# A change to a kernel

A Trainium2 kernel in raw Bass. Each change is traced through the code before it is run; then its result is given, and at the end why.

## The inputs

From the reference program:

~~~python
kernel_name = 'mk_xattn_seq_d1_seqx_r4_0c7efa'
~~~

The reference program's inputs, by name, type and shape:

~~~text
x: float32 [32, 100, 320]
ctx_768: float32 [32, 361, 192]
L0_xattn_n1_g: float32 [320]
L0_xattn_n1_b: float32 [320]
L0_xattn_q1: float32 [320, 320]
L0_xattn_k1: float32 [320, 320]
L0_xattn_v1: float32 [320, 320]
L0_xattn_o1_w: float32 [320, 320]
L0_xattn_o1_b: float32 [320]
L0_xattn_n2_g: float32 [320]
L0_xattn_n2_b: float32 [320]
L0_xattn_q2: float32 [320, 320]
L0_xattn_k2: float32 [192, 320]
L0_xattn_v2: float32 [192, 320]
L0_xattn_o2_w: float32 [320, 320]
L0_xattn_o2_b: float32 [320]
L0_xattn_n3_g: float32 [320]
L0_xattn_n3_b: float32 [320]
L0_xattn_ff_w1: float32 [320, 2560]
L0_xattn_ff_b1: float32 [2560]
L0_xattn_ff_w2: float32 [1280, 320]
L0_xattn_ff_b2: float32 [320]
~~~

## The kernel

This version passes the check below. Parts that the changes do not touch are left out, as marked.

~~~python
from contextlib import ExitStack
import concourse.bass as bass
from concourse import mybir
F32 = mybir.dt.float32
F32R = mybir.dt.float32r
BF16 = mybir.dt.bfloat16
ALU = mybir.AluOpType
ACT = mybir.ActivationFunctionType
AX_X = mybir.AxisListType.X
B, N, D = 32, 100, 320
H, DH = 20, 16
J, C = 361, 192
FF = 1280
EPS = 1e-5
SCALE = DH ** -0.5
P = 128
U = 2
NT = B // U
SL = 6
KS = SL * DH
KM = KS + 3
# ... lines 22 to 29 stand in the diff
HC = H // QH
XB = [(0, 3), (3, HC)]
STEPS = {"first": [(None, 0)], "body": [(0, 1), (1, 0)], "last": [(0, 1), (1, None)]}
NW = 3
# ... lines 34 to 50 stand in the diff
def pv_jobs(x, s):
    return ([] if s is None else [(1, s, g) for g in range(G)]) + ([] if x is None else [(2, x, g) for g in range(G)])
class Plan:
    def __init__(self, name):
        def over(jobs):
            return [job for x, s in STEPS[name] for job in jobs(x, s)]
        self.name = name
        self.work, self.score, self.exp, self.pv = over(work_jobs), over(score_jobs), over(exp_jobs), over(pv_jobs)
        self.work_at = {job: (i % NW, i // NW) for i, job in enumerate(self.work)}
        self.score_at = {job: (i % 2, i // 2) for i, job in enumerate(self.score)}
        self.exp_at = {job: i for i, job in enumerate(self.exp)}
    def on_work(self, k):
        return sum(1 for b, _ in self.work_at.values() if b == k)
    def ahead(self, of_self, u):
        return int(self.name == "body" and of_self and u == 0)
    def pv_before(self, job):
        i = self.exp_at[job] - NPT
        return self.pv.index(self.exp[i][:3]) + 1 if i >= 0 else 0
FIRST, BODY, LAST = Plan("first"), Plan("body"), Plan("last")
class When:
    def __init__(self, plan, t, ahead=0):
# ... lines 72 to 77 stand in the diff
    return [(0, P, 0, w[0:P]), (0, 64, 1, w[P:C]), (64, P, 1, w[P:C])]
def build(nc, x, ctxT, n1_g, n1_b, q1, k1, v1, o1_w, o1_b, n2_g, n2_b, q2, k2, v2, o2_w, o2_b,
          n3_g, n3_b, ff_w1, ff_b1, ff_w2, ff_b2, out):
    x2_dram = nc.dram_tensor("x2_dram", [B * N, D], F32).ap()
    attention_phase(nc, x, ctxT, n1_g, n1_b, (q1, k1, v1), o1_w, o1_b, n2_g, n2_b, q2, k2, v2, o2_w, o2_b,
                    x2_dram.rearrange("(b n) d -> b n d", n=N))
    feed_forward_phase(nc, x2_dram, n3_g, n3_b, ff_w1, ff_b1, ff_w2, ff_b2, out.rearrange("b n d -> (b n) d"))
def attention_phase(nc, x, ctxT, n1_g, n1_b, qkv1, o1_w, o1_b, n2_g, n2_b, q2, k2, v2, o2_w, o2_b, x2_dram):
    with ExitStack() as ctx:
        def sb(name, shape, dt=F32):
            return ctx.enter_context(nc.sbuf_tensor(name, shape, dt))
        names = {"q1": (qkv1[0], 3), "k1": (qkv1[1], 3), "v1": (qkv1[2], 3), "kc": (k2, 2), "vc": (v2, 2),
                 "o1": (o1_w, 3), "q2": (q2, 3), "o2": (o2_w, 3)}
        whi = {k: sb(f"w_{k}_hi", [P, kt, D], F32R) for k, (_, kt) in names.items()}
# ... lines 92 to 135 left out
        xin = two("xin", [N, D])
        x1 = two("x1", [N, D])
# ... lines 138 to 157 left out
        vc = two("vc", [JT[2][1], 3, H, D1])
# ... lines 159 to 168 left out
        score = [ctx.enter_context(nc.psum_tensor(f"score{i}", [P, 512], F32)) for i in range(2)]
# ... lines 170 to 172 left out
        def sem(name, per, first=0):
            s = ctx.enter_context(nc.semaphore(name))
            PER[s], START[s] = per, first
            return s
        def shared(name, count):
            s = sem(name, count(BODY), 1)
            BEFORE[s] = count(FIRST)
# ... lines 180 to 183 left out
        def sem2(name, per, first=0):
            return [sem(f"{name}{u}", per, first) for u in range(U)]
        x_landed, ctx_landed, x2_stored = sem2("x_landed", 16), sem2("ctx_landed", 48), sem2("x2_stored", 16, 16)
        ones_set = sem("ones_set", 0)
        stats_made = sem2("stats_made", 2)
        h_made = sem2("h_made", 2)
        lo_made = sem2("lo_made", 4, 4)
        rest_q_made, rest_k_made, rest_c_made = sem2("rest_q_made", 2, 2), sem2("rest_k_made", 1, 1), sem2("rest_c_made", 3, 3)
        qT_made = sem2("qT_made", 4, 4)
        max_made = sem2("max_made", G + H, G + H)
        mT_made = sem2("mT_made", 4, 4)
        o_normed = sem2("o_normed", 4, 4)
        x1_made, x2_made = sem2("x1_made", 1, 1), sem2("x2_made", 1, 1)
# ... lines 197 to 203 left out
        pv_copied = sem2("pv_copied", 2, 2)
        v_made, vc_made = sem2("v_made", 1, 1), sem2("vc_made", 3, 3)
        kT_made = sem2("kT_made", 2, 2)
        kcT_made = sem2("kcT_made", H // 2, H // 2)
        probs_made = shared("probs_made", lambda plan: len(plan.exp))
        work_ready = [shared(f"work_ready{k}", lambda plan: plan.on_work(k)) for k in range(NW)]
        score_ready = [shared(f"score_ready{k}", lambda plan: len(plan.score) // 2) for k in range(2)]
        exp_ready = [shared(f"exp_ready{k}", lambda plan: len(plan.exp) // 2) for k in range(2)]
        pv_made = shared("pv_made", lambda plan: len(plan.pv))
        dve_step = shared("dve_step", lambda plan: DVE_STEPS[plan.name])
        pool_step = shared("pool_step", lambda plan: POOL_STEPS[plan.name])
        def at(w, s, n):
            if s not in BEFORE:
                return w.t * PER[s] + (w.ahead * PER[s] + START[s] + n)
            if w.plan is FIRST:
                return START[s] + n
            return w.t * PER[s] + (START[s] + BEFORE[s] + n)
        def emptied(w, job, back=0):
            kind, u, i = job
            s, n = {
                "h1": (lo_made[u], 1), "o1t": (lo_made[u], 2), "h2": (lo_made[u], 3), "o2t": (lo_made[u], 4),
                "q1": (rest_q_made[u], 1), "q2": (rest_q_made[u], 2), "k1": (rest_k_made[u], 1),
                "v1": (v_made[u], 1), "kc": (rest_c_made[u], i + 1), "vc": (vc_made[u], i + 1),
                "q1t": (qT_made[u], i + 1), "q2t": (qT_made[u], i + 3), "k1t": (kT_made[u], i + 1),
                "kct": (kcT_made[u], i + 1), "m1t": (mT_made[u], i + 1), "m2t": (mT_made[u], i + 3),
                "o1x": (o_normed[u], i + 1), "o2x": (o_normed[u], i + 3),
                "o1": (x1_made[u], 1), "o2": (x2_made[u], 1),
            }[kind]
            plan = BODY if back else w.plan
            return s, at(When(w.plan, w.t, plan.ahead(kind not in OF_CROSS, u) - back), s, n)
        def wbank(w, job):
            return work[w.plan.work_at[job][0]]
        def wbank16(w, job):
            return wbank(w, job)[:, :].bitcast(BF16)
        def filled(w, job):
            k, n = w.plan.work_at[job]
            return work_ready[k], at(w, work_ready[k], n + 1)
        def q_slots(stack, part):
            return {0: stack[:, :, 0:4:3, :], 1: stack[:, :, 1:5:3, :], 2: stack[:, :, 2, :],
                    "last": stack[:, :, 5, :]}[part]
# ... lines 244 to 251 left out
        def _(sp):
            def load(b, u):
                sp.dma_start(xin[u][:], x[b]).then_inc(x_landed[u], 16)
# ... lines 255 to 263 left out
            with sp.Fori(0, NT - 1) as t:
                now = When(BODY, t)
                for u in range(U):
# ... lines 267 to 269 left out
                    sp.wait_ge(h_made[u], at(now, h_made[u], 1))
                    load(t * U + (U + u), u)
                for u in range(U):
                    sp.wait_ge(x2_made[u], at(now, x2_made[u], 1))
                    sp.dma_start(x2_dram[t * U + u], x2[u][:]).then_inc(x2_stored[u], 16)
            now = When(LAST, NT - 1)
            for u in range(U):
                sp.wait_ge(x2_made[u], at(now, x2_made[u], 1))
# ... lines 278 to 281 left out
        def _(pe):
            filling = [0]
            def fill(w, job):
                assert w.plan.work[filling[0]] == job, (w.plan.work[filling[0]], job)
                filling[0] = (filling[0] + 1) % len(w.plan.work)
                k, n = w.plan.work_at[job]
                if n:
                    pe.wait_ge(*emptied(w, w.plan.work[(n - 1) * NW + k]))
                elif w.plan is not FIRST:
                    pe.wait_ge(*emptied(w, BODY.work[(BODY.on_work(k) - 1) * NW + k], back=1))
            def done(w, ins, job):
                ins.then_inc(work_ready[w.plan.work_at[job][0]], 1)
            def transpose_features(w, job, u):
                fill(w, job)
                for k in range(3):
                    mm = pe.transpose(wbank(w, job)[:, k * N:(k + 1) * N], h[u][:, k * P:(k + 1) * P], identf[0:N, 0:N])
                done(w, mm, job)
            def project(w, job, u, weight, n):
                fill(w, job)
                dst, a, b = wbank(w, job)[0:N, 0:D], t_hi[u], t_lo[u]
                pe.wait_ge(hi_made[u], at(w, hi_made[u], n))
                pe.matmul(dst, a[:, 0, :], whi[weight][:, 0, :], start=True, stop=False)
                pe.matmul(dst, a[:, 0, :], wlo[weight][:, 0, :], start=False, stop=False)
                pe.matmul(dst, a[:, 1, :], whi[weight][:, 1, :], start=False, stop=False)
                pe.matmul(dst, a[:, 1, :], wlo[weight][:, 1, :], start=False, stop=False)
                pe.wait_ge(lo_made[u], at(w, lo_made[u], n))
                pe.matmul(dst, b[:, 0, :], whi[weight][:, 0, :], start=False, stop=False)
                pe.matmul(dst, b[:, 1, :], whi[weight][:, 1, :], start=False, stop=False)
                pe.matmul(dst, a[:, 2, :], whi[weight][:, 2, :], start=False, stop=False)
                done(w, pe.matmul(dst, a[:, 2, :], wlo[weight][:, 2, :], start=False, stop=True), job)
            def project_context(w, u, i):
                pe.wait_ge(ctx_split[u], at(w, ctx_split[u], 1))
                j0, n = JT[i]
                hi0, lo0, last = ctx_hi[:, 0, j0:j0 + n], ctx_lo[:, j0:j0 + n], ctx_hi[:, 1, j0:j0 + n]
                for weight in ("kc", "vc"):
# ... lines 317 to 322 left out
                    pe.matmul(dst, last, whi[weight][:, 1, :], start=False, stop=False)
                    done(w, pe.matmul(dst, last, wlo[weight][:, 1, :], start=False, stop=True), job)
# ... lines 325 to 332 left out
            def transpose_context_stack(w, u, i):
                job = ("kct", u, i)
# ... lines 335 to 340 left out
            def score_bank(w, job):
                n, back, plan = w.plan.score.index(job) - 2, 0, w.plan
                if n < 0:
                    if plan is FIRST:
                        return
                    n, back, plan = n + len(BODY.score), 1, BODY
                a, u, i = plan.score[n]
                before = When(w.plan, w.t, plan.ahead(a == 1, u) - back)
                pe.wait_ge(max_made[u], at(before, max_made[u], (a - 1) * G + i + 1))
            def self_scores(w, u, g):
                k = w.plan.score_at[1, u, g][0]
                score_bank(w, (1, u, g))
                for i in range(HG):
                    hd = g * HG + i
                    mm = pe.matmul(score[k][0:N, i * N:(i + 1) * N], qT[u][0:KS, hd, :], kT[u][0:KS, hd, :],
                                   start=True, stop=True)
                mm.then_inc(score_ready[k], 1)
            def cross_scores(w, u, hd):
                k = w.plan.score_at[2, u, hd][0]
# ... lines 360 to 372 left out
            def scores_for_exp(w, a, u, g, jt):
                e = w.plan.exp_at[a, u, g, jt]
                pe.wait_ge(probs_made, at(w, probs_made, max(e - 1, 0)))
                pe.wait_ge(mT_made[u], at(w, mT_made[u], (a - 1) * 2 + (g * HG + HG - 1) // HB + 1))
                j0, n = JT[jt] if a == 2 else (0, N)
                keys = kcT if a == 2 else kT
                for i in range(HG):
                    hd = g * HG + i
                    mm = pe.matmul(expin[e % 2][0:n, i * N:(i + 1) * N], keys[u][:, hd, j0:j0 + n],
                                   qT[u][:, hd, :], start=True, stop=True)
                mm.then_inc(exp_ready[e % 2], 1)
            def times_v(w, a, u, g):
# ... lines 385 to 390 left out
                pe.wait_ge(probs_made, at(w, probs_made, w.plan.exp_at[a, u, g, tiles[-1]] + 1))
                for some in (range(QH), range(QH, HG)):
                    for jt in tiles:
                        for i in some:
                            hd = g * HG + i
                            n = JT[jt][1] if a == 2 else N
                            v = vc[u][0:n, jt, hd, :] if a == 2 else vs[u][:, hd, :]
                            p0, c0 = 32 * (hd % QH), N * (hd // QH)
                            mm = pe.matmul(attn[p0:p0 + D1, c0:c0 + N], v,
                                           probs[w.plan.exp_at[a, u, g, jt] % NPT][0:n, i * N:(i + 1) * N],
                                           start=(jt == 0), stop=(jt == tiles[-1]))
                mm.then_inc(pv_made, 1)
            def transpose_outputs(w, a, u):
                pe.wait_ge(pv_copied[u], at(w, pv_copied[u], a))
                for i, (c0, c1) in enumerate(XB):
                    job = (f"o{a}x", u, i)
                    fill(w, job)
                    for c in range(c0, c1):
                        mm = pe.transpose(wbank(w, job)[0:N, (c - c0) * P:(c - c0 + 1) * P], pv[u][:, c * N:(c + 1) * N],
                                          identf[:])
                    done(w, mm, job)
            def step(now, x, then, s):
                def cross(first, end):
                    for hd in range(first, end if x is not None else first):
                        cross_scores(now, x, hd)
                def context_stacks(first, end):
# ... lines 417 to 494 stand in the diff
                        pe.wait_ge(pv_copied[s], at(then, pv_copied[s], 1))
# ... lines 496 to 529 stand in the diff
                    pe.wait_ge(stack_q_made[s], at(then, stack_q_made[s], 2))
                    transpose_stack(then, "q2t", s, stack_q[s])
                if x is not None:
                    project(now, ("o2", x, 0), x, "o2", 4)
            start(pe, *work_ready, *score_ready, *exp_ready, pv_made)
            pe.wait_ge(ones_set, 3 * U + 1)
            for m in moments(FIRST, 0):
                step(*m)
            for job in FIRST.work[-NW:]:
                pe.wait_ge(*emptied(When(FIRST, 0), job))
            with pe.Fori(0, NT - 1) as t:
                for m in moments(BODY, t):
                    step(*m)
            for m in moments(LAST, NT - 1):
                step(*m)
        @block.vector
        def _(dve):
# ... lines 547 to 551 left out
            def centre(w, u, a, src):
                link(w, nc.vector.bn_stats(stats[u][:], src[:]))
                nc.vector.memset(spacer[0:1, :], 0.0)
                nc.vector.bn_aggr(mv[u][:], stats[u][:]).then_inc(stats_made[u], 1)
                dve.wait_ge(stats_made[u], at(w, stats_made[u], a))
                link(w, nc.vector.scalar_tensor_tensor(out=centred[u][:], in0=src[:], scalar=mv[u][:, 0:1],
                                                       in1=vec[f"n{a}_g"][:], op0=ALU.subtract, op1=ALU.mult))
            def normalise(w, u, a):
                b = vec[f"n{a}_b"]
                dve.wait_ge(rstd_made[u], at(w, rstd_made[u], a))
                nc.vector.scalar_tensor_tensor(out=h[u][:, D:D + 64], in0=centred[u][:, 2 * P:D], scalar=rstd[u][:],
                                               in1=b[:, 2 * P:D], op0=ALU.mult, op1=ALU.add)
                nc.vector.scalar_tensor_tensor(out=h[u][:, 0:D], in0=centred[u][:], scalar=rstd[u][:],
                                               in1=b[:], op0=ALU.mult, op1=ALU.add).then_inc(h_made[u], 1)
            def lows(w, job, u, n):
                dve.wait_ge(hi_made[u], at(w, hi_made[u], n))
                v = wbank(w, job)[:, 0:3 * N].rearrange("p (k n) -> p k n", k=3)
                nc.vector.tensor_tensor(t_hi[u][64:P, 2, :], v[64:P, 2, :], t_hi[u][64:P, 2, :].bitcast(F32),
                                        ALU.subtract)
                nc.vector.tensor_tensor(t_lo[u][:], v[:, 0:2, :], t_hi[u][:, 0:2, :].bitcast(F32),
                                        ALU.subtract).then_inc(lo_made[u], 1)
            def rest(w, job, n, first, dst, made):
                nc.vector.tensor_tensor(heads(dst[:]), heads(wbank(w, job)[0:n, 0:D]), first,
                                        ALU.subtract).then_inc(made, 1)
            def rest_q_of(w, kind, u, n):
                dve.wait_ge(p0_q_made[u], at(w, p0_q_made[u], n))
                rest(w, (kind, u, 0), N, stack_q[u][:, :, 0, :], rest_q[u], rest_q_made[u])
            def rest_c_of(w, u, i):
                dve.wait_ge(p0_c_made[u], at(w, p0_c_made[u], i + 1))
                rest(w, ("kc", u, i), JT[i][1], stack_c[i][:, :, 0, :], rest_c[i], rest_c_made[u])
            def copy_q(w, kind, u):
                for i in range(2):
                    job = (kind, u, i)
                    dve.wait_ge(*filled(w, job))
                    nc.vector.tensor_copy(qT[u][0:KS, i * HB:(i + 1) * HB, :],
                                          wbank16(w, job)[0:KS, 0:HB * N].rearrange("p (h n) -> p h n", h=HB))\
                        .then_inc(qT_made[u], 1)
# ... lines 589 to 595 left out
            def maxima(w, a, u, i):
                k, n = w.plan.score_at[a, u, i]
                dve.wait_ge(score_ready[k], at(w, score_ready[k], n + 1))
                if a == 1:
                    dst, src = neg_max[u][:, i * HG:(i + 1) * HG], \
                        score[k][0:N, 0:HG * N].rearrange("p (h j) -> p h j", h=HG)
                else:
                    dst, src = neg_max[u][:, i:i + 1], score[k][0:N, 0:J]
                nc.vector.tensor_reduce(dst, src, AX_X, ALU.max, negate=True).then_inc(max_made[u], 1)
            def divide(w, a, u):
                for i, (c0, c1) in enumerate(XB):
                    job = (f"o{a}x", u, i)
                    dve.wait_ge(*filled(w, job))
                    h0, h1 = c0 * QH, c1 * QH
                    o = wbank(w, job)[0:N, 0:(c1 - c0) * P].rearrange("p (h d) -> p h d", d=32)
                    link(w, nc.vector.reciprocal(rden[u][:, h0:h1].unsqueeze(2), o[:, :, DH:D1]))
                    r = rden[u][:, h0:h1].unsqueeze(2).broadcast_to([N, h1 - h0, DH])
                    if h1 == H:
                        nc.vector.tensor_tensor(heads(h[u][:, D:D + 64]), o[:, 16 - h0:, 0:DH], r[:, 16 - h0:, :],
                                                ALU.mult)
                    nc.vector.tensor_tensor(heads(h[u][:, h0 * DH:h1 * DH]), o[:, :, 0:DH], r,
                                            ALU.mult).then_inc(o_normed[u], 1)
            def add_residual(w, a, u, dst, made):
                job = (f"o{a}", u, 0)
                dve.wait_ge(*filled(w, job))
                dve.wait_ge(xres_made[u], at(w, xres_made[u], a))
                nc.vector.tensor_tensor(dst[:], wbank(w, job)[0:N, 0:D], xres[u][:], ALU.add).then_inc(made, 1)
            def step(now, x, then, s):
                def cross_maxima(first, end):
# ... lines 625 to 667 stand in the diff
                if s is not None:
                    divide(then, 1, s)
                    lows(then, ("o1t", s, 0), s, 2)
                    add_residual(then, 1, s, x1[s], x1_made[s])
                    dve.wait_ge(x1_made[s], at(then, x1_made[s], 1))
# ... lines 673 to 682 stand in the diff
                    dve.wait_ge(x2_stored[x], at(now, x2_stored[x], 0))
                    add_residual(now, 2, x, x2[x], x2_made[x])
            start(dve, dve_step, *lo_made, *rest_q_made, *rest_k_made, *rest_c_made, *qT_made, *max_made, *mT_made,
                  *o_normed, *x1_made, *x2_made)
            nc.vector.memset(attn[:, :], 0.0).then_inc(ones_set, 1)
            for u in range(U):
                nc.vector.memset(kT[u][KS:KM, :, :], 1.0).then_inc(ones_set, 1)
# ... lines 690 to 695 stand in the diff
            links[0] = 0
            with dve.Fori(0, NT - 1) as t:
                for m in moments(BODY, t):
                    step(*m)
            assert links[0] == DVE_STEPS["body"], links
            links[0] = 0
            for m in moments(LAST, NT - 1):
                step(*m)
        @block.scalar
        def _(act):
            def high(w, job, u):
                act.wait_ge(*filled(w, job))
                nc.scalar.copy(t_hi[u][:], wbank(w, job)[:, 0:3 * N].rearrange("p (k n) -> p k n", k=3))\
                    .then_inc(hi_made[u], 1)
            def first_q(w, kind, u):
                job = (kind, u, 0)
                act.wait_ge(*filled(w, job))
                src = wbank(w, job)[0:N, 0:D]
                nc.scalar.copy(q_slots(stack_q[u], "last"), heads(src))
                nc.scalar.copy(q_slots(stack_q[u], 0), repeated(src, N, 2)).then_inc(p0_q_made[u], 1)
# ... lines 716 to 721 left out
            def context_parts(w, u, i):
                n = JT[i][1]
                first_k(w, ("kc", u, i), n, stack_c[i], p0_c_made[u])
                copy_v(w, ("vc", u, i), n, vc[u][0:n, i], vc_made[u])
            def exponentials(w, a, u, g, jt):
                e = w.plan.exp_at[a, u, g, jt]
                n = JT[jt][1] if a == 2 else N
                act.wait_ge(exp_ready[e % 2], at(w, exp_ready[e % 2], e // 2 + 1))
                act.wait_ge(pv_made, at(w, pv_made, w.plan.pv_before((a, u, g, jt))))
                nc.scalar.activation(probs[e % NPT][0:n, :], expin[e % 2][0:n, 0:HG * N], ACT.Exp,
                                     scale=SCALE).then_inc(probs_made, 1)
            def copy_product(w, a, u):
                act.wait_ge(pv_made, at(w, pv_made, w.plan.pv.index((a, u, G - 1)) + 1))
                nc.scalar.copy(pv[u][:], attn[:, 0:HC * N]).then_inc(pv_copied[u], 1)
            def copy_k(w, u):
                for i in range(2):
                    job = ("k1t", u, i)
                    act.wait_ge(*filled(w, job))
                    nc.scalar.copy(kT[u][0:KS, i * HB:(i + 1) * HB, :],
                                   wbank16(w, job)[0:KS, 0:HB * N].rearrange("p (h n) -> p h n", h=HB))\
                        .then_inc(kT_made[u], 1)
            def copy_context(w, u, i):
                job = ("kct", u, i)
                act.wait_ge(*filled(w, job))
                nc.scalar.copy(kcT[u][0:KS, 2 * i:2 * i + 2, 0:J],
                               wbank16(w, job)[0:KS, 0:2 * JP].rearrange("p (h j) -> p h j", h=2)[:, :, 0:J])\
                    .then_inc(kcT_made[u], 1)
            def step(now, x, then, s):
                def cross_exponentials(*tiles):
                    for g, jt in tiles if x is not None else ():
                        exponentials(now, 2, x, g, jt)
                def context_copies(first, end):
# ... lines 754 to 791 stand in the diff
                    copy_product(now, 2, x)
                context_copies(9, 10)
                if x is not None:
                    high(now, ("o2t", x, 0), x)
            start(act, probs_made, *pv_copied, *v_made, *vc_made, *kT_made, *kcT_made)
            for m in moments(FIRST, 0):
                step(*m)
            with act.Fori(0, NT - 1) as t:
                for m in moments(BODY, t):
                    step(*m)
            for m in moments(LAST, NT - 1):
                step(*m)
        @block.gpsimd
        def _(pool):
# ... lines 806 to 810 left out
            def inverse_deviation(w, u, a):
                pool.wait_ge(stats_made[u], at(w, stats_made[u], a))
                link(w, nc.gpsimd.tensor_tensor(var_eps[u][:], mv[u][:, 1:2], eps[0:N, :], ALU.add))
                nc.gpsimd.tensor_tensor(rstd[u][:], var_eps[u][:], neg_half[0:N, :], ALU.pow)\
                    .then_inc(rstd_made[u], 1)
            def residual(w, u, a, src):
                nc.gpsimd.tensor_tensor(xres[u][:], src[:], vec[f"o{a}_b"][:], ALU.add).then_inc(xres_made[u], 1)
            def split_context(w, after, u):
                pool.wait_ge(ctx_landed[u], at(after, ctx_landed[u], 48))
                link(w, nc.gpsimd.tensor_tensor(ctx_hi[:], ctx_raw[u][:], one[:].unsqueeze(2).broadcast_to([P, 2, J]),
                                                ALU.mult))
                link(w, nc.gpsimd.tensor_tensor(ctx_hi[64:P, 1, :], ctx_raw[u][64:P, 1, :],
                                                ctx_hi[64:P, 1, :].bitcast(F32), ALU.subtract))
                nc.gpsimd.tensor_tensor(ctx_lo[:], ctx_raw[u][:, 0, :], ctx_hi[:, 0, :].bitcast(F32),
                                        ALU.subtract).then_inc(ctx_split[u], 1)
# ... lines 826 to 831 left out
            def more_parts_q(w, u, n):
                pool.wait_ge(rest_q_made[u], at(w, rest_q_made[u], n))
                more_parts(w, q_slots, stack_q[u], rest_q[u], N, stack_q_made[u])
            def more_parts_c(w, u, i):
                pool.wait_ge(rest_c_made[u], at(w, rest_c_made[u], i + 1))
                more_parts(w, k_slots, stack_c[i], rest_c[i], JT[i][1], stack_c_made[u])
            def split_maxima(w, a, u, i):
                pool.wait_ge(max_made[u], at(w, max_made[u], (i + 1) * 2 if a == 1 else G + (i + 1) * HB))
                c = slice(i * HB, (i + 1) * HB)
                ones = one[0:N, :].broadcast_to([N, HB])
                m, r, parts = neg_max[u][:, c], max_rest[u][:, c], max_parts[u][:, c, :]
                link(w, nc.gpsimd.tensor_tensor(parts[:, :, 0], m, ones, ALU.mult))
                link(w, nc.gpsimd.tensor_tensor(r, m, parts[:, :, 0], ALU.subtract))
                link(w, nc.gpsimd.tensor_tensor(parts[:, :, 1], r, ones, ALU.mult))
# ... lines 846 to 877 stand in the diff
            assert links[0] == POOL_STEPS["first"], links
            links[0] = 0
            with pool.Fori(0, NT - 1) as t:
                for m in moments(BODY, t):
                    step(*m)
            assert links[0] == POOL_STEPS["body"], links
            links[0] = 0
            for m in moments(LAST, NT - 1):
                step(*m)
def make_identity(nc, pool, ident, step):
    nc.gpsimd.memset(ident[:], 0.0).then_inc(step, 1)
    pool.wait_ge(step, 1)
    nc.gpsimd.affine_select(out=ident[:], in_=ident[:], compare_op=ALU.not_equal, fill=1.0, base=0,
# ... lines 891 to 896 left out
def feed_forward_phase(nc, x2, n3_g, n3_b, ff_w1, ff_b1, ff_w2, ff_b2, out):
    with ExitStack() as ctx:
# ... lines 899 to 981 left out
        def sem(name, per, first=0):
            s = ctx.enter_context(nc.semaphore(name))
            PER[s], START[s] = per, first
# ... lines 985 to 988 left out
        def at(t, s, n):
            assert n > 0 or START[s] > 0, s
            return t * PER[s] + (START[s] + n)
# ... lines 992 to 994 left out
        stats_made, h_made, lo_made, hidden_made, y_made = (
# ... lines 996 to 1004 left out
        def _(sp):
# ... lines 1006 to 1013 left out
            with sp.Fori(0, NF - 1) as t:
                for i in range(TT):
                    sp.wait_ge(h_made, at(t, h_made, i + 1))
# ... lines 1017 to 1025 left out
        def _(pe):
            start(pe, turned)
            with pe.Fori(0, NF) as t:
                for i in range(TT):
                    pe.wait_ge(lo_made, at(t, lo_made, max(i - 1, 0)))
                    pe.wait_ge(h_made, at(t, h_made, i + 1))
# ... lines 1032 to 1060 left out
        def _(dve):
# ... lines 1062 to 1074 left out
            with dve.Fori(0, NF) as t:
# ... lines 1076 to 1080 left out
                for i in range(TT):
# ... lines 1082 to 1089 left out
                    nc.vector.scalar_tensor_tensor(out=hb[:, 0:D], in0=centred[i % 2][:], scalar=rstd[i][:],
                                                   in1=vec["b"][:], op0=ALU.mult, op1=ALU.add).then_inc(h_made, 1)
# ... lines 1092 to 1156 left out
_WEIGHTS = ["n1_g", "n1_b", "q1", "k1", "v1", "o1_w", "o1_b", "n2_g", "n2_b", "q2", "k2", "v2", "o2_w", "o2_b",
# ... lines 1158 to 1173 left out
~~~

## The check

Each version is built for the chip and then run in the instruction-level simulator with its race detector on. The run must end, and the outputs must be finite and agree with the reference within bounds. A version can fail by a data race, a semaphore race, a deadlock, NaN or inf, wrong values, a read of memory that it has not written, or a refusal by the build. The simulator fills memory that was never written with NaN and refuses most reads of bytes that still belong to an earlier tile. The race detector takes semaphore waits and drains, with what follows from them, as order. Queue order serves between TensorE's matmuls and transposes, except in the row-tile case below; on another engine it does not order a compute instruction's write after an earlier compute instruction's read, whatever the distance. It also counts as data races, when nothing orders them, two engines on one PSUM bank and 32-partition quadrant, reads included; two matmuls from different row tiles of one tiling mode into one bank and quadrant; and two Pool instructions in which different Q7 cores both read or both write the same 16 partitions, the cores being counted from each operand's start partition. A wait on an engine's compute instruction covers its earlier compute instructions. Most reads of SBUF or PSUM bytes last written under another tensor's name are refused, padding included.

## Change 1, to the kernel above

~~~diff
--- before.py
+++ after.py
@@ -22,8 +22,8 @@
 JT = [(0, 120), (120, 120), (240, 121)]
 JP = 362
 G, HG = 4, 5
-DVE_STEPS = {"first": 6, "body": 16, "last": 10}
-POOL_STEPS = {"first": 18, "body": 44, "last": 26}
+DVE_STEPS = {"first": 8, "body": 16, "last": 8}
+POOL_STEPS = {"first": 19, "body": 44, "last": 25}
 HB = 10
 D1 = DH + 1
 QH = 4
@@ -34,17 +34,17 @@
 NPT = 6
 OF_CROSS = ("m2t", "o2x", "o2t", "o2")
 def work_jobs(x, s):
-    order = [("kc", 0), ("vc", 0), ("h1", 0), ("kc", 1), ("vc", 1), ("q1", 0), ("k1", 0), ("v1", 0),
-             ("kc", 2), ("vc", 2), ("q1t", 0), ("q1t", 1), ("k1t", 0), ("k1t", 1), ("kct", 0), ("kct", 1),
-             ("m1t", 0), ("m1t", 1), ("m2t", 0), ("m2t", 1), ("kct", 2), ("kct", 3), ("o1x", 0), ("o1x", 1),
-             ("kct", 4), ("o1t", 0), ("kct", 5), ("o1", 0), ("kct", 6), ("h2", 0), ("kct", 7), ("q2", 0),
-             ("kct", 8), ("o2x", 0), ("o2x", 1), ("kct", 9), ("o2t", 0), ("q2t", 0), ("q2t", 1), ("o2", 0)]
+    order = [("h1", 0), ("q1", 0), ("k1", 0), ("v1", 0), ("kc", 0), ("vc", 0), ("kc", 1), ("vc", 1),
+             ("q1t", 0), ("q1t", 1), ("k1t", 0), ("k1t", 1), ("kc", 2), ("vc", 2), ("m1t", 0), ("m1t", 1),
+             ("m2t", 0), ("m2t", 1), ("kct", 0), ("o1x", 0), ("o1x", 1), ("kct", 1), ("o1t", 0), ("kct", 2), ("o1", 0),
+             ("kct", 3), ("kct", 4), ("kct", 5), ("h2", 0), ("kct", 6), ("q2", 0), ("kct", 7), ("kct", 8), ("kct", 9),
+             ("o2x", 0), ("o2x", 1), ("o2t", 0), ("q2t", 0), ("q2t", 1), ("o2", 0)]
     whose = {kind: x if kind in OF_CROSS else s for kind, _ in order}
     return [(kind, whose[kind], i) for kind, i in order if whose[kind] is not None]
 def score_jobs(x, s):
     cross = [] if x is None else [(2, x, hd) for hd in range(H)]
     own = [] if s is None else [(1, s, g) for g in range(G)]
-    return cross[:16] + own[:2] + cross[16:17] + own[2:] + cross[17:]
+    return cross + own
 def exp_jobs(x, s):
     return ([] if s is None else [(1, s, g, 0) for g in range(G)]) + \
         ([] if x is None else [(2, x, g, j) for g in range(G) for j in range(3)])
@@ -72,6 +72,8 @@
         self.plan, self.t, self.ahead = plan, t, ahead
 def moments(plan, t):
     return [(When(plan, t), x, When(plan, t, plan.ahead(True, s)), s) for x, s in STEPS[plan.name]]
+def coming(now, x, s):
+    return (now, 1 - s) if x is None else (When(BODY, now.t, 1), x)
 def rows3(w):
     return [(0, P, 0, w[0:P]), (0, P, 1, w[P:2 * P]), (0, 64, 2, w[2 * P:D]), (64, P, 2, w[2 * P:D])]
 def rows2(w):
@@ -417,78 +419,70 @@
                     for i in range(first, end if s is not None else first):
                         pe.wait_ge(stack_c_made[s], at(then, stack_c_made[s], 3))
                         transpose_context_stack(then, s, i)
+                if s is not None:
+                    pe.wait_ge(h_made[s], at(then, h_made[s], 1))
+                    transpose_features(then, ("h1", s, 0), s)
                 if x is not None:
                     pe.wait_ge(qT_made[x], at(now, qT_made[x], 4))
                 cross(0, 2)
                 if s is not None:
+                    project(then, ("q1", s, 0), s, "q1", 1)
+                cross(2, 4)
+                if s is not None:
+                    project(then, ("k1", s, 0), s, "k1", 1)
+                cross(4, 6)
+                if s is not None:
+                    project(then, ("v1", s, 0), s, "v1", 1)
+                cross(6, 8)
+                if s is not None:
                     project_context(then, s, 0)
-                cross(2, 4)
-                if s is not None:
-                    pe.wait_ge(h_made[s], at(then, h_made[s], 1))
-                    transpose_features(then, ("h1", s, 0), s)
-                cross(4, 5)
+                cross(8, 11)
                 if s is not None:
                     project_context(then, s, 1)
-                cross(5, 6)
-                if s is not None:
-                    project(then, ("q1", s, 0), s, "q1", 1)
-                cross(6, 8)
-                if s is not None:
-                    project(then, ("k1", s, 0), s, "k1", 1)
-                cross(8, 9)
-                if s is not None:
-                    project(then, ("v1", s, 0), s, "v1", 1)
-                cross(9, 11)
-                if s is not None:
-                    project_context(then, s, 2)
                 cross(11, 13)
                 if s is not None:
                     pe.wait_ge(stack_q_made[s], at(then, stack_q_made[s], 1))
                     transpose_stack(then, "q1t", s, stack_q[s])
-                cross(13, 15)
+                cross(13, 16)
                 if s is not None:
                     pe.wait_ge(stack_k_made[s], at(then, stack_k_made[s], 1))
                     transpose_stack(then, "k1t", s, stack_k[s])
-                cross(15, 16)
-                if s is not None:
-                    pe.wait_ge(qT_made[s], at(then, qT_made[s], 2))
-                    pe.wait_ge(kT_made[s], at(then, kT_made[s], 2))
-                    self_scores(then, s, 0)
-                    self_scores(then, s, 1)
-                cross(16, 17)
-                if s is not None:
-                    self_scores(then, s, 2)
-                    self_scores(then, s, 3)
-                cross(17, 20)
-                context_stacks(0, 2)
-                if s is not None:
-                    pe.wait_ge(pv_copied[s], at(then, pv_copied[s], 0))
+                cross(16, 20)
+                if s is not None:
+                    for g in range(G):
+                        pe.wait_ge(qT_made[s], at(then, qT_made[s], g // 2 + 1))
+                        pe.wait_ge(kT_made[s], at(then, kT_made[s], g // 2 + 1))
+                        self_scores(then, s, g)
+                    project_context(then, s, 2)
                     transpose_max(then, 1, s)
                     scores_for_exp(then, 1, s, 0, 0)
                     scores_for_exp(then, 1, s, 1, 0)
+                    pe.wait_ge(pv_copied[s], at(then, pv_copied[s], 0))
                     times_v(then, 1, s, 0)
                     scores_for_exp(then, 1, s, 2, 0)
                     times_v(then, 1, s, 1)
                     scores_for_exp(then, 1, s, 3, 0)
                     times_v(then, 1, s, 2)
+                    times_v(then, 1, s, 3)
                 if x is not None:
                     transpose_max(now, 2, x)
                     scores_for_exp(now, 2, x, 0, 0)
-                if s is not None:
-                    times_v(then, 1, s, 3)
-                if x is not None:
                     scores_for_exp(now, 2, x, 0, 1)
+                context_stacks(0, 1)
+                if s is not None:
+                    transpose_outputs(then, 1, s)
+                if x is not None:
                     scores_for_exp(now, 2, x, 0, 2)
-                context_stacks(2, 4)
-                if s is not None:
-                    transpose_outputs(then, 1, s)
-                if x is not None:
                     scores_for_exp(now, 2, x, 1, 0)
-                    scores_for_exp(now, 2, x, 1, 1)
-                context_stacks(4, 5)
+                context_stacks(1, 2)
                 if s is not None:
                     pe.wait_ge(o_normed[s], at(then, o_normed[s], 2))
                     transpose_features(then, ("o1t", s, 0), s)
+                if x is not None:
+                    scores_for_exp(now, 2, x, 1, 1)
+                context_stacks(2, 3)
+                if s is not None:
+                    project(then, ("o1", s, 0), s, "o1", 2)
                 if x is not None:
                     scores_for_exp(now, 2, x, 1, 2)
                     if s is not None:
@@ -496,34 +490,33 @@
                     else:
                         pe.wait_ge(pv_copied[1 - x], at(now, pv_copied[1 - x], 2))
                     times_v(now, 2, x, 0)
-                context_stacks(5, 6)
-                if s is not None:
-                    project(then, ("o1", s, 0), s, "o1", 2)
+                context_stacks(3, 4)
                 if x is not None:
                     scores_for_exp(now, 2, x, 2, 0)
                     scores_for_exp(now, 2, x, 2, 1)
-                context_stacks(6, 7)
+                context_stacks(4, 6)
+                if s is not None:
+                    pe.wait_ge(h_made[s], at(then, h_made[s], 2))
+                    transpose_features(then, ("h2", s, 0), s)
                 if x is not None:
                     scores_for_exp(now, 2, x, 2, 2)
                     times_v(now, 2, x, 1)
-                if s is not None:
-                    pe.wait_ge(h_made[s], at(then, h_made[s], 2))
-                    transpose_features(then, ("h2", s, 0), s)
+                context_stacks(6, 7)
+                if s is not None:
+                    project(then, ("q2", s, 0), s, "q2", 3)
                 if x is not None:
                     scores_for_exp(now, 2, x, 3, 0)
                     scores_for_exp(now, 2, x, 3, 1)
+                    times_v(now, 2, x, 2)
                 context_stacks(7, 8)
-                if s is not None:
-                    project(then, ("q2", s, 0), s, "q2", 3)
                 if x is not None:
                     scores_for_exp(now, 2, x, 3, 2)
-                    times_v(now, 2, x, 2)
+                context_stacks(8, 9)
+                if x is not None:
                     times_v(now, 2, x, 3)
-                context_stacks(8, 9)
+                context_stacks(9, 10)
                 if x is not None:
                     transpose_outputs(now, 2, x)
-                context_stacks(9, 10)
-                if x is not None:
                     pe.wait_ge(o_normed[x], at(now, o_normed[x], 4))
                     transpose_features(now, ("o2t", x, 0), x)
                 if s is not None:
@@ -625,43 +618,28 @@
                     for hd in range(first, end if x is not None else first):
                         maxima(now, 2, x, hd)
                 if s is not None:
-                    dve.wait_ge(x_landed[s], at(then, x_landed[s], 16))
-                    centre(then, s, 1, xin[s])
-                cross_maxima(0, 2)
-                if s is not None:
-                    normalise(then, s, 1)
-                cross_maxima(2, 3)
-                if s is not None:
-                    rest_c_of(then, s, 0)
+                    lows(then, ("h1", s, 0), s, 1)
+                cross_maxima(0, 3)
+                if s is not None:
+                    rest_q_of(then, "q1", s, 1)
                 cross_maxima(3, 5)
-                if s is not None:
-                    lows(then, ("h1", s, 0), s, 1)
-                cross_maxima(5, 6)
-                if s is not None:
-                    rest_c_of(then, s, 1)
-                cross_maxima(6, 7)
-                if s is not None:
-                    rest_q_of(then, "q1", s, 1)
-                cross_maxima(7, 9)
                 if s is not None:
                     dve.wait_ge(p0_k_made[s], at(then, p0_k_made[s], 1))
                     rest(then, ("k1", s, 0), N, stack_k[s][:, :, 0, :], rest_k[s], rest_k_made[s])
-                cross_maxima(9, 11)
-                if s is not None:
+                cross_maxima(5, 9)
+                if s is not None:
+                    rest_c_of(then, s, 0)
+                cross_maxima(9, 12)
+                if s is not None:
+                    rest_c_of(then, s, 1)
+                cross_maxima(12, 13)
+                if s is not None:
+                    copy_q(then, "q1t", s)
+                cross_maxima(13, 20)
+                if s is not None:
+                    for g in range(G):
+                        maxima(then, 1, s, g)
                     rest_c_of(then, s, 2)
-                cross_maxima(11, 13)
-                if s is not None:
-                    copy_q(then, "q1t", s)
-                cross_maxima(13, 16)
-                if s is not None:
-                    maxima(then, 1, s, 0)
-                    maxima(then, 1, s, 1)
-                cross_maxima(16, 17)
-                if s is not None:
-                    maxima(then, 1, s, 2)
-                    maxima(then, 1, s, 3)
-                cross_maxima(17, 20)
-                if s is not None:
                     copy_max(then, 1, s)
                 if x is not None:
                     copy_max(now, 2, x)
@@ -673,10 +651,17 @@
                     centre(then, s, 2, x1[s])
                     normalise(then, s, 2)
                     lows(then, ("h2", s, 0), s, 3)
+                if now.plan is not LAST:
+                    after, u = coming(now, x, s)
+                    dve.wait_ge(x_landed[u], at(after, x_landed[u], 16))
+                    centre(after, u, 1, xin[u])
+                if s is not None:
                     rest_q_of(then, "q2", s, 2)
                 if x is not None:
                     divide(now, 2, x)
                     lows(now, ("o2t", x, 0), x, 4)
+                if now.plan is not LAST:
+                    normalise(after, u, 1)
                 if s is not None:
                     copy_q(then, "q2t", s)
                 if x is not None:
@@ -690,6 +675,10 @@
                 nc.vector.memset(kcT[u][KS:KM, :, :], 1.0).then_inc(ones_set, 1)
                 nc.vector.memset(vs[u][:, :, DH:D1], 1.0)
                 nc.vector.memset(vc[u][:, :, :, DH:D1], 1.0).then_inc(ones_set, 1)
+            now = When(FIRST, 0)
+            dve.wait_ge(x_landed[0], at(now, x_landed[0], 16))
+            centre(now, 0, 1, xin[0])
+            normalise(now, 0, 1)
             for m in moments(FIRST, 0):
                 step(*m)
             assert links[0] == DVE_STEPS["first"], links
@@ -754,38 +743,37 @@
                     for i in range(first, end if s is not None else first):
                         copy_context(then, s, i)
                 if s is not None:
-                    context_parts(then, s, 0)
                     high(then, ("h1", s, 0), s)
-                    context_parts(then, s, 1)
                     first_q(then, "q1", s)
                     first_k(then, ("k1", s, 0), N, stack_k[s], p0_k_made[s])
                     copy_v(then, ("v1", s, 0), N, vs[s], v_made[s])
+                    context_parts(then, s, 0)
+                    context_parts(then, s, 1)
+                    copy_k(then, s)
                     context_parts(then, s, 2)
-                    copy_k(then, s)
-                context_copies(0, 2)
-                if s is not None:
                     for g in range(G):
                         exponentials(then, 1, s, g, 0)
-                cross_exponentials((0, 0))
-                if s is not None:
                     copy_product(then, 1, s)
-                cross_exponentials((0, 1), (0, 2))
-                context_copies(2, 4)
-                cross_exponentials((1, 0), (1, 1))
-                context_copies(4, 5)
+                cross_exponentials((0, 0), (0, 1))
+                context_copies(0, 1)
+                cross_exponentials((0, 2), (1, 0))
+                context_copies(1, 2)
                 if s is not None:
                     high(then, ("o1t", s, 0), s)
+                cross_exponentials((1, 1))
+                context_copies(2, 3)
                 cross_exponentials((1, 2))
-                context_copies(5, 6)
+                context_copies(3, 4)
                 cross_exponentials((2, 0), (2, 1))
+                context_copies(4, 6)
+                if s is not None:
+                    high(then, ("h2", s, 0), s)
+                cross_exponentials((2, 2))
                 context_copies(6, 7)
-                cross_exponentials((2, 2))
-                if s is not None:
-                    high(then, ("h2", s, 0), s)
+                if s is not None:
+                    first_q(then, "q2", s)
                 cross_exponentials((3, 0), (3, 1))
                 context_copies(7, 8)
-                if s is not None:
-                    first_q(then, "q2", s)
                 cross_exponentials((3, 2))
                 context_copies(8, 9)
                 if x is not None:
@@ -846,32 +834,34 @@
                 nc.gpsimd.tensor_tensor(parts[:, :, 2], r, parts[:, :, 1], ALU.subtract).then_inc(parts_made[u], 1)
             def step(now, x, then, s):
                 if s is not None:
-                    inverse_deviation(then, s, 1)
-                    pool.wait_ge(x_landed[s], at(then, x_landed[s], 16))
                     residual(then, s, 1, xin[s])
-                    more_parts_c(then, s, 0)
                     more_parts_q(then, s, 1)
                     pool.wait_ge(rest_k_made[s], at(then, rest_k_made[s], 1))
                     more_parts(then, k_slots, stack_k[s], rest_k[s], N, stack_k_made[s])
+                    more_parts_c(then, s, 0)
                     more_parts_c(then, s, 1)
                 if x is not None:
                     split_maxima(now, 2, x, 0)
                 if s is not None:
-                    more_parts_c(then, s, 2)
                     for i in range(2):
                         split_maxima(then, 1, s, i)
                 if x is not None:
                     split_maxima(now, 2, x, 1)
+                if s is not None:
+                    more_parts_c(then, s, 2)
+                    inverse_deviation(then, s, 2)
+                    residual(then, s, 2, x1[s])
+                if now.plan is not LAST:
+                    after, u = coming(now, x, s)
+                    inverse_deviation(after, u, 1)
+                if s is not None:
+                    more_parts_q(then, s, 2)
                 if now.plan is not LAST:
                     pool.wait_ge(*filled(then, ("vc", s, 2)))
-                    after = When(BODY, now.t, 1) if x is not None else now
-                    split_context(now, after, 1 - s)
-                if s is not None:
-                    inverse_deviation(then, s, 2)
-                    residual(then, s, 2, x1[s])
-                    more_parts_q(then, s, 2)
+                    split_context(now, after, u)
             start(pool, pool_step)
             now = When(FIRST, 0)
+            inverse_deviation(now, 0, 1)
             split_context(now, now, 0)
             for m in moments(FIRST, 0):
                 step(*m)
~~~

### Trace

1. Hunks, in order.
 - Link constants: `DVE_STEPS` becomes 8/16/8, `POOL_STEPS` 19/44/25.
 - `work_jobs` is reordered over the three work PSUM banks. `score_jobs` becomes `cross + own` over two score banks.
 - `coming(now, x, s)` is new: it names the next item's `When` and buffer index.
 - PE step: h1 first, context projections later, self scores after all 20 cross scores, context stacks moved.
 - DVE step: `centre`/`normalise` of norm 1 leave the step's start. They run one step earlier, for `u` from `coming`; a preamble does item 0. This touches `xin`, `stats`, `mv`, `centred`, `rstd`, `h`.
 - ACT step: same reordering.
 - Pool step: `inverse_deviation(then, s, 1)` and the `x_landed` wait leave the start. `residual(then, s, 1, xin[s])` now comes first. `inverse_deviation(after, u, 1)` goes near the end, `split_context` goes last, and a preamble call is added.

2. Link counts. `centre` has 2 links and `divide` has 2.
 - DVE FIRST: preamble 2, divide 2, centre 2, coming centre 2 = 8. Body step: 2+2+2+2 = 8, twice 16. LAST: 6 + 2 = 8.
 - Pool: `inverse_deviation` has one link. FIRST makes three calls instead of two (18 to 19), the body is unchanged, LAST loses one (25).
 - The asserts hold.

3. Does PE fill in the order of `work_jobs`? PE issues h1, q1, k1, v1, kc0/vc0, kc1/vc1, q1t×2, k1t×2, kc2/vc2, m1t×2, m2t×2, kct0, o1x×2, kct1, o1t, kct2, o1, kct3, kct4, kct5, h2, kct6, q2, kct7, kct8, kct9, o2x×2, o2t, q2t×2, o2. The list says the same. FIRST drops the six cross jobs and LAST keeps only those. The assert in `fill` is met.

4. Can the banks deadlock? kc2 is job 12 (bank 0), vc2 13 (bank 1), m1t 14 and 15 (banks 2 and 0). m1t 1 waits for `rest_c_made` of kc2. DVE makes `rest_c_of(then, s, 2)` after its own maxima and before `copy_max`, and ACT copies kc2 after `copy_k`. kct0 waits for all three `stack_c_made`. Pool's `more_parts_c(then, s, 2)` follows the split maxima, which need only scores issued earlier. No cycle appears.

5. Score banks: PE issues cross 0..19, then own 0..3. DVE takes maxima in that order. FIRST has 4 and the body 48, both even, so parity carries over. This closes.

6. Does the early `centre` index the right item? At body t, step (0,1), `coming` gives u=0 with ahead 1, so `x_landed[0]` must reach 16(t+1)+16. SP loads that in iteration t after `h_made[0]` ≥ 2t+1, made one step earlier. Step (1,0) does u=1 likewise. FIRST gives u=1 at t=0. LAST skips it. Body runs t=0..NT-2, so the last prefetch is NT-1. Consistent, and no circular wait shows. SP lines 267 to 269 are left out, so any further wait there cannot be checked.

7. `h[u]` reuse: `normalise(after, u, 1)` overwrites `h[x]`, which PE read for o2t. DVE's `lows(now, ("o2t", x, 0), x, 4)` precedes it and waits for `hi_made`. ACT makes that only after `filled` of o2t, so PE's read has ended. Closed by that wait.

8. `stats`, `mv`, `centred`, `rstd`, `var_eps` of `u = x`: the previous `normalise(…, 2)` on that index was a step earlier. DVE has since waited on `hi_made` for h2, which descends from that `normalise`. Pool rewrites `var_eps` and `rstd` only after `stats_made[u]`, a DVE increment after those reads. These close.

9. `xin[s]` read by Pool without its `x_landed` wait: `inverse_deviation(after, u, 1)` waited for `stats_made`, and that `bn_aggr` follows DVE's `x_landed` wait. The arrival of the data is therefore ordered.

10. What now orders Pool's write of `xres[s]` in `residual(then, s, 1, xin[s])` after the previous reader? `residual` is printed whole: one `tensor_tensor` into `xres[u][:]`, then `.then_inc(xres_made[u], 1)`, with no wait of its own. The last reader is `add_residual(now, 2, x, x2[x], x2_made[x])`, DVE's final instruction in the preceding step, and that step's x is this step's s.

11. Before the change, Pool opened the step with `inverse_deviation(then, s, 1)`. Its `stats_made[s]` came from a `centre` that DVE issued at the start of the same step, after the earlier `add_residual`. A wait on it therefore covered the read.

12. After the change, take body t=0.
 - In step (0,1), x=0, DVE runs `centre(after, 0, 1, xin[0])`, `rest_q_of(then, "q2", …)`, `divide(now, 2, 0)`, lows, `normalise(after, 0, 1)`, `copy_q`, then the `x2_stored` wait and `add_residual(now, 2, 0, …)`, which reads `xres[0]`.
 - Pool's last waits on DVE in that step are `stats_made[0]` for the coming norm and `rest_q_made[1]` in `more_parts_q(then, 1, 2)`. DVE issues both increments before the read.
 - Then come `filled(then, ("vc", 1, 2))`, a PE increment from the middle of the step; `ctx_landed[0]`; and Pool's own links.
 - Step (1,0), s=0, opens with the write of `xres[0]`.

13. Could another of those waits carry the order? The vc2 fill on PE is far before o2. `ctx_landed[0]` at t+1 comes from an SP load; the store's wait `x2_made[0]` at t stands in SP's later loop, and making the load wait for it would block the split. The load for step (0,1) can at most follow `x2_made` of t-1. `pool_step` links order Pool with itself only. Nothing reaches the read of `xres[0]`.

14. The timing makes it real. Between `rest_q_made` and `add_residual`, DVE still depends on the o2x transposes, divide, the o2t transpose, `lows` and the o2 projection on PE. Pool has only `more_parts_q` and a context split left. Pool may replace `xres[0]` (x1 + o2_b) with the next item's xin + o1_b before DVE adds it. `xres_made` has then merely grown, so DVE's `wait_ge` still passes. The Trainium skill's overview says engines synchronise only through semaphores and unsynchronised access to one memory is a hazard.

15. Weighing: bank order, link totals, `h` reuse and prefetch indexing close. The `xres` write after read is unordered on every body trip and also into LAST, whatever the schedule. Wrong values could follow from it, but the detector would meet the unordered pair first. The forecast is a data race on `xres[u]` between Pool's `residual` and DVE's second `add_residual`.

Verdict before the run: it fails with a data race (chance of passing: 5 in 100).

### Result

The version failed with a data race.

~~~text
RaceCondition: Single-core race (core 0)
READ(xres0) without proper synchronization with prior op WRITE(xres0) which is Pool instruction #81, but this READ is only synchronized with Pool instructions through #77.
Prior Instruction I-4577 :  PL TensorTensor out=[dt.float32@xres0_set:[[320, 100], [1, 320]]] in=[dt.float32@xin0_set:[[320, 100], [1, 320]], dt.float32@o1_b_rows_set:[[320, 100], [1, 320]]] op=AluOpType.add  update:S[xres_made0]++1
Current Instruction I-3381 : DVE TensorTensor wait:S[xres_made0]>=R[DVE_tmp_3310] out=[dt.float32@x20_set:[[320, 100], [1, 320]]] in=[dt.float32@work0_set:[[512, 100], [1, 320]], dt.float32@xres0_set:[[320, 100], [1, 320]]] op=AluOpType.add  update:S[x2_made0]++1
~~~

## Trying a fix

Steps 10 to 14 found it. Pool instruction #81 is `residual` writing `xres0` from `xin0`; the reader is DVE's second `add_residual` into `x20`, synchronized with Pool only through #77. Pool must wait for that reader's `x2_made[s]` increment before `residual(then, s, 1, xin[s])`.

~~~diff
--- before.py
+++ after.py
@@ -835,4 +835,5 @@
             def step(now, x, then, s):
                 if s is not None:
+                    pool.wait_ge(x2_made[s], at(then, x2_made[s], 0))
                     residual(then, s, 1, xin[s])
                     more_parts_q(then, s, 1)
~~~

For item n the wait asks for n + 1: the start value 1 plus n finished items, so item n - 1's second residual add is over. Item 0 needs only the start value. The awaited add needs `q2t` and `o2`, whose Pool work stands earlier, so no cycle appears. Link counts stay. The main risk is the left-out SP lines, which must order the next `xin` load after Pool's read, or a second race hidden so far. Chance of passing: 86 in 100.

The patched version passed the check.

The run confirms that the wait orders Pool's write after DVE's read, and the check found no second fault; it was not run on a chip. The patch cures the fault. It gives up only the overlap of `residual` with the end of DVE's preceding step, which was the race. Moving `residual` behind `more_parts_q(then, s, 1)` would be another place to mend, since its `rest_q_made[s]` is made after that read.

## Why change 1 failed

The deciding rule, from the message and the Trainium skill's overview, is that engines are ordered only through semaphores. Before the change, Pool's wait on `stats_made[s]` protected `xres[s]`, because DVE issued that `centre` after its last read of the buffer. The change moved the `centre` ahead of the read. A chip can be harmed too: DVE may add the next item's residual.

The trace in hindsight. The trace's forecast was right. Steps 10 to 12 decided it. The link totals 8/16/8 and 19/44/25 recount correctly. Step 3 is false, without effect, in "LAST keeps only those": LAST runs the step (0, 1) with all 40 jobs, and only its second step, (1, None), is left with the six cross jobs. Step 6 is false, without effect, in "made one step earlier": `h_made[0]` reaches 2t+1 in step (0,1) of trip t-1, two steps before, or in the preamble for t=0.

Step 13's "making the load wait for it would block the split" cannot be settled here: `add_residual` needs nothing from the split, but DVE's `centre(after, u, 1, xin[u])` before it needs SP's load of `xin`, and whether that load stands behind the context load lies in lines left out. Its "can at most follow `x2_made` of t-1" guesses at SP lines left out. The message settles that nothing carried the order.

Step 9 orders only the arrival of `xin`. Whether SP's next load waits for `residual` lies in left-out lines; the patched version passes, so no race was found there.

To carry over. When a producer is moved earlier, check each wait on it that also ordered a buffer's rewrite after the last read on another engine. Here `stats_made` had protected `xres` without naming it.
